# Prologue of the hand-synchronised three-pass GNN kernel: finer interleaving of the second batch's aggregation and normalisation with the first batch's second layer, and a later split of the third layer's weights

A Trainium2 kernel in raw Bass, reviewed for correctness before it was run.

## The reference

~~~python
import numpy as np
import jax
import jax.numpy as jnp
def _softmax(x, axis=-1):
    return jax.nn.softmax(x, axis=axis)
def _gelu(x):
    return jax.nn.gelu(x, approximate=True)
def _silu(x):
    return jax.nn.silu(x)
def _sigmoid(x):
    return jax.nn.sigmoid(x)
def _layernorm(x, axis=-1, eps=1e-05):
    m = jnp.mean(x, axis=axis, keepdims=True)
    v = jnp.var(x, axis=axis, keepdims=True)
    return (x - m) / jnp.sqrt(v + eps)
def _scatter_add(tgt, idx, src, axis=0):
    return tgt.at[idx].add(src)
def _segment_sum(src, seg, n):
    return jax.ops.segment_sum(src, seg, n)
kernel_name = 'mk_adj_resnorm_d2_adj_r2_34768e'
def setup_inputs(seed: int=0):
    np.random.seed(seed)
    _w = jnp.asarray
    def _rec_inputs():
        import jax
        import jax.numpy as jnp
        _gk = jax.random.key(seed)
        x = -0.0003929 + 0.9999 * jax.random.normal(jax.random.fold_in(_gk, 1), (16, 512, 256), jnp.float32)
        _w = (1.0 + jnp.arange(512, dtype=jnp.float32)) ** (-0.5)
        _w = _w / _w.mean()
        _pij = jnp.clip(0.00390625 * _w[:, None] * _w[None, :], 0.0, 1.0)
        _a = jax.random.uniform(jax.random.fold_in(_gk, 2), (16, 512, 512)) < _pij
        _a = jnp.logical_or(_a, jnp.eye(512, dtype=bool))
        _af = _a.astype(jnp.float32)
        _af = _af * jax.random.uniform(jax.random.fold_in(_gk, 3), (16, 512, 512), jnp.float32, 0.05, 1)
        adj = _af
        return (x, adj)
    x, adj = _rec_inputs()
    def _L0_gnn_setup():
        import jax, jax.numpy as jnp
        import numpy as np
        B, N, C_IN, C_OUT = (8, 2048, 256, 256)
        key = jax.random.key(seed)
        k1, k2, k3, k4 = jax.random.split(key, 4)
        node_features = jax.random.normal(k1, (B, N, C_IN), dtype=jnp.float32)
        adj_matrix = jax.random.uniform(k2, (B, N, N), dtype=jnp.float32)
        W = jax.random.normal(k3, (C_IN, C_OUT), dtype=jnp.float32) / np.sqrt(C_IN)
        b = jax.random.normal(k4, (C_OUT,), dtype=jnp.float32) * 0.01
        return {'node_features': node_features, 'adj_matrix': adj_matrix, 'W': W, 'b': b}
    _L0_gnn_all = _L0_gnn_setup()
    _L0_gnn_in = {k: v for k, v in _L0_gnn_all.items() if k in ('W', 'b')}
    del _L0_gnn_all
    def _L1_gnn_setup():
        import jax, jax.numpy as jnp
        import numpy as np
        B, N, F_IN, F_HID, F_OUT = (32, 512, 256, 256, 256)
        def _gcn_layer(x, adj, W, b):
            support = jnp.einsum('bnf,fh->bnh', x, W)
            return jnp.einsum('bnm,bmh->bnh', adj, support) + b
        key = jax.random.key(seed)
        ks = jax.random.split(key, 8)
        def xavier(k, fan_in, fan_out):
            bound = float(np.sqrt(6.0 / (fan_in + fan_out)))
            return jax.random.uniform(k, (fan_in, fan_out), jnp.float32, -bound, bound)
        return {'batch_graph': jax.random.normal(ks[0], (B, N, F_IN), jnp.float32), 'adj': jax.random.uniform(ks[1], (B, N, N), jnp.float32), 'W1': xavier(ks[2], F_IN, F_HID), 'b1': jnp.zeros((F_HID,), jnp.float32), 'W2': xavier(ks[3], F_HID, F_HID), 'b2': jnp.zeros((F_HID,), jnp.float32), 'W3': xavier(ks[4], F_HID, F_OUT), 'b3': jnp.zeros((F_OUT,), jnp.float32)}
    _L1_gnn_all = _L1_gnn_setup()
    _L1_gnn_in = {k: v for k, v in _L1_gnn_all.items() if k in ('W1', 'b1', 'W2', 'b2', 'W3', 'b3')}
    del _L1_gnn_all
    return {'x': x, 'adj': adj, 'L0_gnn_W': _L0_gnn_in['W'], 'L0_gnn_b': _L0_gnn_in['b'], 'L1_gnn_W1': _L1_gnn_in['W1'], 'L1_gnn_b1': _L1_gnn_in['b1'], 'L1_gnn_W2': _L1_gnn_in['W2'], 'L1_gnn_b2': _L1_gnn_in['b2'], 'L1_gnn_W3': _L1_gnn_in['W3'], 'L1_gnn_b3': _L1_gnn_in['b3']}
def reference(x, adj, L0_gnn_W, L0_gnn_b, L1_gnn_W1, L1_gnn_b1, L1_gnn_W2, L1_gnn_b2, L1_gnn_W3, L1_gnn_b3):
    import jax
    import jax.numpy as jnp
    def _L0_gnn_ref(node_features, adj_matrix, W, b):
        import jax, jax.numpy as jnp
        import numpy as np
        B, N, C_IN, C_OUT = (8, 2048, 256, 256)
        num_neighbours = adj_matrix.sum(axis=-1, keepdims=True)
        h = jnp.einsum('bni,io->bno', node_features, W) + b
        h = jnp.einsum('bnm,bmo->bno', adj_matrix, h)
        return h / num_neighbours
    def _L1_gnn_ref(batch_graph, adj, W1, b1, W2, b2, W3, b3):
        import jax, jax.numpy as jnp
        import numpy as np
        B, N, F_IN, F_HID, F_OUT = (32, 512, 256, 256, 256)
        def _gcn_layer(x, adj, W, b):
            support = jnp.einsum('bnf,fh->bnh', x, W)
            return jnp.einsum('bnm,bmh->bnh', adj, support) + b
        x = jax.nn.relu(_gcn_layer(batch_graph, adj, W1, b1))
        x = jax.nn.relu(_gcn_layer(x, adj, W2, b2))
        out = _gcn_layer(x, adj, W3, b3)
        return out
    x = _layernorm(x + _L0_gnn_ref(x, adj, L0_gnn_W, L0_gnn_b), axis=-1)
    x = _layernorm(x + _L1_gnn_ref(x, adj, L1_gnn_W1, L1_gnn_b1, L1_gnn_W2, L1_gnn_b2, L1_gnn_W3, L1_gnn_b3), axis=-1)
    return x
_drawn_inputs = setup_inputs
def setup_inputs(seed=0):
    import zlib
    import numpy as np
    out = dict(_drawn_inputs(seed))
    spreads = {'L1_gnn_b1': (0.0, 0.1), 'L1_gnn_b2': (0.0, 0.1), 'L1_gnn_b3': (0.0, 0.1)}
    factors = {'L0_gnn_b': 4.781}
    for name, (base, spread) in spreads.items():
        noise = np.random.default_rng([zlib.crc32(name.encode()), seed]).standard_normal(out[name].shape)
        drawn = base * np.exp(spread * noise) if base else spread * noise
        out[name] = jnp.asarray(drawn.astype(out[name].dtype))
    for name, factor in factors.items():
        out[name] = (out[name] * factor).astype(out[name].dtype)
    return out
~~~

## The kernel before

This version passed the check below.

~~~python
from contextlib import ExitStack
import concourse.bass as bass
from concourse import mybir
ALU = mybir.AluOpType
ACT = mybir.ActivationFunctionType
F32 = mybir.dt.float32
F32R = mybir.dt.float32r
P = 128
RING = 3
DMA = 16
EPS = 1e-5
ONES = 2
def build(nc, xT, x, adjT, w0, w1, w2, w3, b0, b1, b2, b3, out):
    NB = x.shape[0]
    T = x.shape[2]
    F = x.shape[3]
    KF = F // P
    N = T * P
    TURNS = (NB - 1) // RING
    assert NB == TURNS * RING + 1
    with ExitStack() as ctx:
        def sb(name, shape, dt):
            return ctx.enter_context(nc.sbuf_tensor(name, shape, dt))
        def sem(name):
            return ctx.enter_context(nc.semaphore(name))
        xT_raw = sb("xT_raw", [P, KF, N], F32)
        x_raw = sb("x_raw", [P, T, F], F32)
        adj_raw = sb("adj_raw", [P, T, N], F32)
        w_raw = sb("w_raw", [P, 4, KF, F], F32)
        b0_all = sb("b0_all", [P, F], F32)
        b3_all = sb("b3_all", [P, F], F32)
        b1_col = sb("b1_col", [P, KF], F32)
        b2_col = sb("b2_col", [P, KF], F32)
        eps_col = sb("eps_col", [P, 1], F32)
        sqrt_eps = sb("sqrt_eps", [P, 1], F32)
        def pair(name, shape):
            return sb(name + "_hi", shape, F32R), sb(name + "_lo", shape, F32R)
        w_hi, w_lo = pair("w", [P, 4, KF, F])
        xT_hi, xT_lo = pair("xT", [P, KF, N])
        adj_hi, adj_lo = pair("adj", [P, RING, T, N])
        h_hi, h_lo = pair("h", [P, T, F + ONES])
        x1_hi, x1_lo = pair("x1", [P, T, F])
        g_hi, g_lo = pair("g", [P, KF, N])
        x2_hi, x2_lo = pair("x2", [P, KF, N])
        s2_hi, s2_lo = pair("s2", [P, T, F])
        x3_hi, x3_lo = pair("x3", [P, KF, N])
        s3_hi, s3_lo = pair("s3", [P, T, F])
        xb = sb("xb", [P, T, F], F32)
        v1 = sb("v1", [P, T, F], F32)
        x1 = sb("x1", [P, T, F], F32)
        x1b = sb("x1b", [P, RING, T, F], F32)
        relu = sb("relu", [P, KF, N], F32)
        v2 = sb("v2", [P, T, F], F32)
        y = sb("y", [P, T, F], F32)
        inv_rows = sb("inv_rows", [P, T], F32)
        stats1 = sb("stats1", [P, T, 6], F32)
        stats2 = sb("stats2", [P, T, 6], F32)
        moments1 = sb("moments1", [P, T, 2], F32)
        moments2 = sb("moments2", [P, T, 2], F32)
        std1 = sb("std1", [P, T], F32)
        std2 = sb("std2", [P, T], F32)
        rstd1 = sb("rstd1", [P, T], F32)
        rstd2 = sb("rstd2", [P, T], F32)
        bank_b = [ctx.enter_context(nc.psum_tensor(f"bank_b{j}", [P, 512], F32)) for j in range(T)]
        bank_a = [ctx.enter_context(nc.psum_tensor(f"bank_a{j}", [P, 512], F32)) for j in range(T)]
        w_loaded = [sem(f"w{n}_loaded") for n in range(4)]
        b_loaded = [sem(f"b{n}_loaded") for n in range(4)]
        xT_loaded = [sem(f"xT_half{n}_loaded") for n in range(2)]
        x_loaded = sem("x_loaded")
        adj_loaded = [sem(f"adj_half{n}_loaded") for n in range(2)]
        stored = sem("stored")
        eps_set = sem("eps_set")
        ones_set = sem("ones_set")
        w_hi_ready = sem("w_hi_ready")
        w_split = sem("w_split")
        w0_hi_ready = sem("w0_hi_ready")
        w0_split = sem("w0_split")
        xT_hi_ready = sem("xT_hi_ready")
        xT_split = sem("xT_split")
        adj_hi_ready = sem("adj_hi_ready")
        adj_split = sem("adj_split")
        xb_ready = sem("xb_ready")
        p0_done = sem("p0_done")
        p1_done = sem("p1_done")
        p2_done = sem("p2_done")
        p3_done = sem("p3_done")
        p4_done = sem("p4_done")
        p5_done = sem("p5_done")
        p6_done = sem("p6_done")
        p7_done = sem("p7_done")
        h_hi_ready = sem("h_hi_ready")
        h_split = sem("h_split")
        inv_ready = sem("inv_ready")
        v1_ready = sem("v1_ready")
        stats1_ready = sem("stats1_ready")
        moments1_ready = sem("moments1_ready")
        std1_ready = sem("std1_ready")
        rstd1_ready = sem("rstd1_ready")
        x1_ready = sem("x1_ready")
        x1b_ready = sem("x1b_ready")
        x1_hi_ready = sem("x1_hi_ready")
        x1_split = sem("x1_split")
        g_hi_ready = sem("g_hi_ready")
        g_split = sem("g_split")
        x2_hi_ready = sem("x2_hi_ready")
        x2_split = sem("x2_split")
        s2_hi_ready = sem("s2_hi_ready")
        s2_split = sem("s2_split")
        x3_hi_ready = sem("x3_hi_ready")
        x3_split = sem("x3_split")
        s3_hi_ready = sem("s3_hi_ready")
        s3_split = sem("s3_split")
        v2_ready = sem("v2_ready")
        stats2_ready = sem("stats2_ready")
        moments2_ready = sem("moments2_ready")
        std2_ready = sem("std2_ready")
        rstd2_ready = sem("rstd2_ready")
        y_ready = sem("y_ready")
        def at(batch, per, n):
            turn, r = batch
            return turn * (RING * per) + (r * per + n)
        def before(batch, n=1):
            return batch[0], batch[1] - n
        def slot(batch):
            return batch[1] % RING
        FIRST, LAST = (0, 0), (TURNS - 1, RING)
        def three_passes(pe, acc, st, mv, start, stop):
            pe.matmul(acc, st[0], mv[0], start=start, stop=False)
            pe.matmul(acc, st[0], mv[1], start=False, stop=False)
            return pe.matmul(acc, st[1], mv[0], start=False, stop=stop)
        block = ctx.enter_context(nc.Block())
        @block.sync
        def _(sp):
            sp.sem_inc(stored, DMA)
            def half_of(half, n):
                return slice(half * n // 2, (half + 1) * n // 2)
            for half in range(2):
                cols = half_of(half, N)
                sp.dma_start(xT_raw[:, :, cols], xT[0, :, :, cols]).then_inc(xT_loaded[half], DMA)
            for half in range(2):
                tiles = half_of(half, T)
                sp.dma_start(adj_raw[:, tiles, :], adjT[0, :, tiles, :]).then_inc(adj_loaded[half], DMA)
            sp.dma_start(x_raw[:, :, :], x[0]).then_inc(x_loaded, DMA)
            sp.dma_start(b0_all[:, :], b0.partition_broadcast(P)).then_inc(b_loaded[0], DMA)
            sp.dma_start(b1_col[:, :], b1).then_inc(b_loaded[1], DMA)
            sp.dma_start(b2_col[:, :], b2).then_inc(b_loaded[2], DMA)
            def load(i):
                for half in range(2):
                    cols = half_of(half, N)
                    sp.wait_ge(xT_split, i * 2 + (half - 1))
                    sp.dma_start(xT_raw[:, :, cols], xT[i, :, :, cols]).then_inc(xT_loaded[half], DMA)
                sp.wait_ge(xb_ready, i * T)
                sp.dma_start(x_raw[:, :, :], x[i]).then_inc(x_loaded, DMA)
                for half in range(2):
                    tiles = half_of(half, T)
                    sp.wait_ge(adj_split, i * T + ((half + 1) * T // 2 - T))
                    sp.dma_start(adj_raw[:, tiles, :], adjT[i, :, tiles, :]).then_inc(adj_loaded[half], DMA)
            load(1)
            sp.dma_start(b3_all[:, :], b3.partition_broadcast(P)).then_inc(b_loaded[3], DMA)
            for n, w in ((1, w1), (2, w2), (3, w3)):
                sp.dma_start(w_raw[:, n, :, :], w).then_inc(w_loaded[n], DMA)
            with sp.Fori(2, NB) as i:
                load(i)
                sp.wait_ge(y_ready, (i - 1) * T)
                sp.dma_start(out[i - 2], y[:, :, :]).then_inc(stored, DMA)
            sp.wait_ge(y_ready, (NB - 1) * T)
            sp.dma_start(out[NB - 2], y[:, :, :]).then_inc(stored, DMA)
            for j in range(T):
                sp.wait_ge(y_ready, (NB - 1) * T + j + 1)
                sp.dma_start(out[NB - 1, :, j, :], y[:, j, :]).then_inc(stored, DMA)
            sp.wait_ge(stored, (1 + NB - 1 + T) * DMA)
        @block.tensor
        def _(pe):
            def xw_product(done, bank, st, n, ready):
                for j in range(T):
                    cols = slice(j * P, (j + 1) * P)
                    ready(j)
                    for k in range(KF):
                        mm = three_passes(pe, bank[j][:, 0:F], (st[0][:, k, cols], st[1][:, k, cols]),
                                          (w_hi[:, n, k, :], w_lo[:, n, k, :]), k == 0, k == KF - 1)
                    mm.then_inc(done, 1)
            def p0(nxt, reader, read):
                def ready(j):
                    if j % (T // 2) == 0:
                        pe.wait_ge(xT_split, at(nxt, 2, j // (T // 2) + 1))
                    if reader is not None:
                        pe.wait_ge(reader, at(read, T, j + 1))
                xw_product(p0_done, bank_b, (xT_hi, xT_lo), 0, ready)
            def p1(new, tiles=range(T)):
                pe.wait_ge(h_split, at(new, T, T))
                pe.wait_ge(adj_split, at(new, T, T))
                s = slot(new)
                for j in tiles:
                    cols = slice(j * P, (j + 1) * P)
                    for k in range(T):
                        mm = three_passes(pe, bank_b[j][:, 0:F + ONES],
                                          (adj_hi[:, s, k, cols], adj_lo[:, s, k, cols]),
                                          (h_hi[:, k, :], h_lo[:, k, :]), k == 0, k == T - 1)
                    mm.then_inc(p1_done, 1)
            def adj_product_T(batch, done, banks, st, split):
                s = slot(batch)
                for f in range(KF):
                    cols = slice(f * P, (f + 1) * P)
                    for k in range(T):
                        if f == 0:
                            pe.wait_ge(split, at(batch, T, k + 1))
                        mm = three_passes(pe, banks[f][:, :], (st[0][:, k, cols], st[1][:, k, cols]),
                                          (adj_hi[:, s, k, :], adj_lo[:, s, k, :]), k == 0, k == T - 1)
                    mm.then_inc(done, 1)
            def p2(new):
                adj_product_T(new, p2_done, bank_a[2:4], (x1_hi, x1_lo), x1_split)
            def p3(new):
                pe.wait_ge(g_split, at(new, KF, KF))
                for f in range(KF):
                    cols = slice(f * P, (f + 1) * P)
                    for k in range(KF):
                        mm = three_passes(pe, bank_a[f][:, :], (w_hi[:, 1, k, cols], w_lo[:, 1, k, cols]),
                                          (g_hi[:, k, :], g_lo[:, k, :]), k == 0, k == KF - 1)
                    mm.then_inc(p3_done, 1)
            def p4(old):
                pe.wait_ge(x2_split, at(old, KF, KF))
                xw_product(p4_done, bank_a, (x2_hi, x2_lo), 2, lambda j: None)
            def p5(old):
                pe.wait_ge(s2_split, at(old, T, T))
                adj_product_T(old, p5_done, bank_a[0:2], (s2_hi, s2_lo), s2_split)
            def p6(old, reader, read):
                pe.wait_ge(x3_split, at(old, KF, KF))
                xw_product(p6_done, bank_b, (x3_hi, x3_lo), 3,
                           lambda j: pe.wait_ge(reader, at(read, T, j + 1)))
            def p7(old, tiles=range(T)):
                pe.wait_ge(s3_split, at(old, T, T))
                s = slot(old)
                for j in tiles:
                    cols = slice(j * P, (j + 1) * P)
                    for k in range(T):
                        mm = three_passes(pe, bank_b[j][:, 0:F],
                                          (adj_hi[:, s, k, cols], adj_lo[:, s, k, cols]),
                                          (s3_hi[:, k, :], s3_lo[:, k, :]), k == 0, k == T - 1)
                    mm.then_inc(p7_done, 1)
            def step(new):
                old, nxt = before(new), before(new, -1)
                p5(old)
                p2(new)
                p6(old, v1_ready, new)
                p3(new)
                p7(old)
                p0(nxt, v2_ready, old)
                p4(new)
                p1(nxt)
            pe.wait_ge(w0_split, 1)
            p0(FIRST, None, None)
            pe.wait_ge(ones_set, 2 * T)
            p1(FIRST)
            second = before(FIRST, -1)
            p0(second, v1_ready, FIRST)
            p2(FIRST)
            p1(second, range(0, 2))
            pe.wait_ge(w_split, 1)
            p3(FIRST)
            p1(second, range(2, T))
            pe.wait_ge(w_split, 3)
            p4(FIRST)
            with pe.Fori(0, TURNS - 1) as turn:
                for r in range(1, RING + 1):
                    step((turn, r))
            for r in range(1, RING):
                step((TURNS - 1, r))
            old = before(LAST)
            p5(old)
            p2(LAST)
            p6(old, v1_ready, LAST)
            p3(LAST)
            p7(old, range(0, 2))
            p4(LAST)
            p7(old, range(2, 3))
            p5(LAST)
            p7(old, range(3, T))
            p6(LAST, v2_ready, old)
            p7(LAST)
        @block.scalar
        def _(act):
            def copy_hi(dst, src):
                return act.activation(dst, src, ACT.Copy)
            def split_w(n):
                act.wait_ge(w_loaded[n], DMA)
                copy_hi(w_hi[:, n, :, :], w_raw[:, n, :, :]).then_inc(w_hi_ready, 1)
            def split_xT(nxt, half):
                cols = slice(half * N // 2, (half + 1) * N // 2)
                act.wait_ge(xT_loaded[half], at(nxt, DMA, DMA))
                if nxt is not FIRST:
                    act.wait_ge(p0_done, at(nxt, T, 0))
                copy_hi(xT_hi[:, :, cols], xT_raw[:, :, cols]).then_inc(xT_hi_ready, 1)
            def split_adj(nxt, k):
                if k % (T // 2) == 0:
                    act.wait_ge(adj_loaded[k // (T // 2)], at(nxt, DMA, DMA))
                copy_hi(adj_hi[:, slot(nxt), k, :], adj_raw[:, k, :]).then_inc(adj_hi_ready, 1)
            def h(new):
                for j in range(T):
                    act.wait_ge(p0_done, at(new, T, j + 1))
                    copy_hi(h_hi[:, j, 0:F], bank_b[j][:, 0:F]).then_inc(h_hi_ready, 1)
            def s2(old):
                for j in range(T):
                    act.wait_ge(p4_done, at(old, T, j + 1))
                    copy_hi(s2_hi[:, j, :], bank_a[j][:, 0:F]).then_inc(s2_hi_ready, 1)
            def s3(old):
                for j in range(T):
                    act.wait_ge(p6_done, at(old, T, j + 1))
                    copy_hi(s3_hi[:, j, :], bank_b[j][:, 0:F]).then_inc(s3_hi_ready, 1)
            def std_1(new, j):
                act.wait_ge(moments1_ready, at(new, T, j + 1))
                act.activation(std1[:, j:j + 1], moments1[:, j, 1:2], ACT.Sqrt,
                               bias=eps_col[:, :]).then_inc(std1_ready, 1)
            def x1_split_hi(new, j):
                act.wait_ge(x1_ready, at(new, T, j + 1))
                copy_hi(x1_hi[:, j, :], x1[:, j, :]).then_inc(x1_hi_ready, 1)
            def norm1(new, turns=range(T + 1)):
                for j in turns:
                    if j < T:
                        std_1(new, j)
                    if j >= 1:
                        x1_split_hi(new, j - 1)
            def g(new, f):
                act.wait_ge(p2_done, at(new, KF, f + 1))
                copy_hi(g_hi[:, f, :], bank_a[2 + f][:, :]).then_inc(g_hi_ready, 1)
            def relu_split(done, batch, f, bias, hi, ready):
                act.wait_ge(done, at(batch, KF, f + 1))
                act.activation(relu[:, f, :], bank_a[f][:, :], ACT.Relu, bias=bias[:, f:f + 1])
                act.activation(hi[:, f, :], bank_a[f][:, :], ACT.Relu,
                               bias=bias[:, f:f + 1]).then_inc(ready, 1)
            def x2(new, f):
                if f == 0 and new is not FIRST:
                    act.wait_ge(x3_split, at(before(new), KF, KF))
                relu_split(p3_done, new, f, b1_col, x2_hi, x2_hi_ready)
            def x3(old, f):
                if f == 0:
                    act.wait_ge(x2_split, at(old, KF, KF))
                relu_split(p5_done, old, f, b2_col, x3_hi, x3_hi_ready)
            def norm2(old, tiles=range(T)):
                for j in tiles:
                    act.wait_ge(moments2_ready, at(old, T, j + 1))
                    act.activation(std2[:, j:j + 1], moments2[:, j, 1:2], ACT.Sqrt,
                                   bias=eps_col[:, :]).then_inc(std2_ready, 1)
            def step(new, last=False):
                old, nxt = before(new), before(new, -1)
                if not last:
                    split_adj(nxt, 0)
                x3(old, 0)
                if not last:
                    split_adj(nxt, 1)
                    split_adj(nxt, 2)
                x3(old, 1)
                if not last:
                    split_adj(nxt, 3)
                g(new, 0)
                if not last:
                    split_xT(nxt, 0)
                    split_xT(nxt, 1)
                g(new, 1)
                s3(old)
                x2(new, 0)
                x2(new, 1)
                if not last:
                    norm2(old)
                    h(nxt)
                    s2(new)
                    norm1(nxt)
            act.dma_start(w_raw[:, 0, :, :], w0).then_inc(w_loaded[0], DMA)
            act.wait_ge(eps_set, 1)
            act.activation(sqrt_eps[:, :], eps_col[:, :], ACT.Sqrt)
            second = before(FIRST, -1)
            split_xT(FIRST, 0)
            split_xT(FIRST, 1)
            for k in range(T):
                split_adj(FIRST, k)
            h(FIRST)
            split_xT(second, 0)
            split_xT(second, 1)
            norm1(FIRST)
            split_w(1)
            h(second)
            for k in range(T):
                split_adj(second, k)
            g(FIRST, 0)
            g(FIRST, 1)
            split_w(2)
            split_w(3)
            norm1(second, range(0, 2))
            act.wait_ge(b_loaded[1], DMA)
            act.wait_ge(b_loaded[2], DMA)
            x2(FIRST, 0)
            x2(FIRST, 1)
            norm1(second, range(2, T + 1))
            s2(FIRST)
            with act.Fori(0, TURNS - 1) as turn:
                for r in range(1, RING + 1):
                    step((turn, r))
            for r in range(1, RING + 1):
                step((TURNS - 1, r), last=r == RING)
            norm2(before(LAST), range(0, 2))
            s2(LAST)
            norm2(before(LAST), range(2, 3))
            x3(LAST, 0)
            x3(LAST, 1)
            norm2(before(LAST), range(3, T))
            s3(LAST)
            norm2(LAST)
        @block.vector
        def _(dve):
            def sub_hi(lo, full, hi):
                return dve.tensor_tensor(lo, full, hi.bitcast(F32), ALU.subtract)
            def split_w(n):
                dve.wait_ge(w_hi_ready, n)
                sub_hi(w_lo[:, n, :, :], w_raw[:, n, :, :], w_hi[:, n, :, :]).then_inc(w_split, 1)
            def split_xT(nxt, half):
                cols = slice(half * N // 2, (half + 1) * N // 2)
                dve.wait_ge(xT_hi_ready, at(nxt, 2, half + 1))
                sub_hi(xT_lo[:, :, cols], xT_raw[:, :, cols], xT_hi[:, :, cols]).then_inc(xT_split, 1)
            def split_adj(nxt, k):
                s = slot(nxt)
                dve.wait_ge(adj_hi_ready, at(nxt, T, k + 1))
                sub_hi(adj_lo[:, s, k, :], adj_raw[:, k, :], adj_hi[:, s, k, :]).then_inc(adj_split, 1)
            def h(new):
                for j in range(T):
                    dve.wait_ge(h_hi_ready, at(new, T, j + 1))
                    sub_hi(h_lo[:, j, 0:F], bank_b[j][:, 0:F], h_hi[:, j, 0:F]).then_inc(h_split, 1)
            def s2(old):
                for j in range(T):
                    dve.wait_ge(s2_hi_ready, at(old, T, j + 1))
                    sub_hi(s2_lo[:, j, :], bank_a[j][:, 0:F], s2_hi[:, j, :]).then_inc(s2_split, 1)
            def s3(old):
                for j in range(T):
                    dve.wait_ge(s3_hi_ready, at(old, T, j + 1))
                    sub_hi(s3_lo[:, j, :], bank_b[j][:, 0:F], s3_hi[:, j, :]).then_inc(s3_split, 1)
            def norm1(new, turns=range(T + 2)):
                for j in turns:
                    a, b, c = j, j - 1, j - 2
                    if a == 0:
                        dve.wait_ge(xb_ready, at(new, T, T))
                        if new is not FIRST:
                            dve.wait_ge(x1b_ready, at(new, T, 0))
                    if a < T:
                        dve.wait_ge(p1_done, at(new, T, a + 1))
                        dve.reciprocal(inv_rows[:, a:a + 1], bank_b[a][:, F:F + 1]).then_inc(inv_ready, 1)
                    if 0 <= b < T:
                        dve.wait_ge(std1_ready, at(new, T, b + 1))
                        dve.reciprocal(rstd1[:, b:b + 1], std1[:, b:b + 1]).then_inc(rstd1_ready, 1)
                    if a < T:
                        dve.wait_ge(inv_ready, at(new, T, a + 1))
                        dve.scalar_tensor_tensor(v1[:, a, :], bank_b[a][:, 0:F], inv_rows[:, a:a + 1], xb[:, a, :],
                                                 ALU.mult, ALU.add).then_inc(v1_ready, 1)
                    if 0 <= b < T:
                        dve.wait_ge(rstd1_ready, at(new, T, b + 1))
                        dve.tensor_scalar(x1[:, b, :], v1[:, b, :], moments1[:, b, 0:1], rstd1[:, b:b + 1],
                                          ALU.subtract, ALU.mult).then_inc(x1_ready, 1)
                    if a < T:
                        dve.wait_ge(v1_ready, at(new, T, a + 1))
                        dve.bn_stats(stats1[:, a, :], v1[:, a, :]).then_inc(stats1_ready, 1)
                    if 0 <= c < T:
                        dve.wait_ge(x1_hi_ready, at(new, T, c + 1))
                        sub_hi(x1_lo[:, c, :], x1[:, c, :], x1_hi[:, c, :]).then_inc(x1_split, 1)
                    if a < T:
                        dve.wait_ge(eps_set, 1)
                        dve.wait_ge(stats1_ready, at(new, T, a + 1))
                        dve.bn_aggr(moments1[:, a, :], stats1[:, a, :]).then_inc(moments1_ready, 1)
            def g(new, f):
                dve.wait_ge(g_hi_ready, at(new, KF, f + 1))
                sub_hi(g_lo[:, f, :], bank_a[2 + f][:, :], g_hi[:, f, :]).then_inc(g_split, 1)
            def x2(new, f):
                dve.wait_ge(x2_hi_ready, at(new, KF, f + 1))
                sub_hi(x2_lo[:, f, :], relu[:, f, :], x2_hi[:, f, :]).then_inc(x2_split, 1)
            def x3(old, f):
                dve.wait_ge(x3_hi_ready, at(old, KF, f + 1))
                sub_hi(x3_lo[:, f, :], relu[:, f, :], x3_hi[:, f, :]).then_inc(x3_split, 1)
            def norm2(old, turns=range(T + 1)):
                for j in turns:
                    a, b = j, j - 1
                    if a == 0:
                        dve.wait_ge(x1b_ready, at(old, T, T))
                        dve.wait_ge(stored, at(old, DMA, DMA))
                    if a < T:
                        dve.wait_ge(p7_done, at(old, T, a + 1))
                        dve.tensor_tensor(v2[:, a, :], bank_b[a][:, 0:F], x1b[:, slot(old), a, :],
                                          ALU.add).then_inc(v2_ready, 1)
                    if b >= 0:
                        dve.wait_ge(std2_ready, at(old, T, b + 1))
                        dve.reciprocal(rstd2[:, b:b + 1], std2[:, b:b + 1]).then_inc(rstd2_ready, 1)
                    if a < T:
                        dve.wait_ge(v2_ready, at(old, T, a + 1))
                        dve.bn_stats(stats2[:, a, :], v2[:, a, :]).then_inc(stats2_ready, 1)
                    if b >= 0:
                        dve.wait_ge(rstd2_ready, at(old, T, b + 1))
                        dve.tensor_scalar(y[:, b, :], v2[:, b, :], moments2[:, b, 0:1], rstd2[:, b:b + 1],
                                          ALU.subtract, ALU.mult).then_inc(y_ready, 1)
                    if a < T:
                        dve.wait_ge(eps_set, 1)
                        dve.wait_ge(stats2_ready, at(old, T, a + 1))
                        dve.bn_aggr(moments2[:, a, :], stats2[:, a, :]).then_inc(moments2_ready, 1)
            def step(new, last=False):
                old, nxt = before(new), before(new, -1)
                if not last:
                    split_adj(nxt, 0)
                x3(old, 0)
                if not last:
                    split_adj(nxt, 1)
                    split_adj(nxt, 2)
                x3(old, 1)
                if not last:
                    split_adj(nxt, 3)
                g(new, 0)
                if not last:
                    split_xT(nxt, 0)
                    split_xT(nxt, 1)
                g(new, 1)
                s3(old)
                x2(new, 0)
                x2(new, 1)
                if not last:
                    norm2(old)
                    h(nxt)
                    s2(new)
                    norm1(nxt)
            dve.memset(eps_col[:, :], EPS).then_inc(eps_set, 1)
            for j in range(T):
                dve.memset(h_hi[:, j, F:F + ONES].bitcast(F32), 1.0).then_inc(ones_set, 1)
                dve.memset(h_lo[:, j, F:F + ONES].bitcast(F32), 0.0).then_inc(ones_set, 1)
            dve.wait_ge(w_loaded[0], DMA)
            dve.tensor_copy(w_hi[:, 0, :, :], w_raw[:, 0, :, :]).then_inc(w0_hi_ready, 1)
            dve.wait_ge(w0_hi_ready, 1)
            sub_hi(w_lo[:, 0, :, :], w_raw[:, 0, :, :], w_hi[:, 0, :, :]).then_inc(w0_split, 1)
            second = before(FIRST, -1)
            split_xT(FIRST, 0)
            split_xT(FIRST, 1)
            for k in range(T):
                split_adj(FIRST, k)
            h(FIRST)
            split_xT(second, 0)
            split_xT(second, 1)
            norm1(FIRST)
            split_w(1)
            h(second)
            for k in range(T):
                split_adj(second, k)
            g(FIRST, 0)
            g(FIRST, 1)
            split_w(2)
            split_w(3)
            norm1(second, range(0, 2))
            x2(FIRST, 0)
            x2(FIRST, 1)
            norm1(second, range(2, T + 2))
            s2(FIRST)
            with dve.Fori(0, TURNS - 1) as turn:
                for r in range(1, RING + 1):
                    step((turn, r))
            for r in range(1, RING + 1):
                step((TURNS - 1, r), last=r == RING)
            norm2(before(LAST), range(0, 2))
            s2(LAST)
            norm2(before(LAST), range(2, 3))
            x3(LAST, 0)
            x3(LAST, 1)
            norm2(before(LAST), range(3, T + 1))
            s3(LAST)
            norm2(LAST)
        @block.gpsimd
        def _(pool):
            def add_b0(batch):
                pool.wait_ge(x_loaded, at(batch, DMA, DMA))
                for j in range(T):
                    if batch is not FIRST:
                        pool.wait_ge(v1_ready, at(batch, T, j + 1 - T))
                    pool.tensor_tensor(xb[:, j, :], x_raw[:, j, :], b0_all[:, :], ALU.add).then_inc(xb_ready, 1)
            def add_b3(batch):
                for j in range(T):
                    pool.wait_ge(x1_ready, at(batch, T, j + 1))
                    pool.tensor_tensor(x1b[:, slot(batch), j, :], x1[:, j, :], b3_all[:, :],
                                       ALU.add).then_inc(x1b_ready, 1)
            pool.wait_ge(b_loaded[0], DMA)
            add_b0(FIRST)
            pool.wait_ge(b_loaded[3], DMA)
            add_b3(FIRST)
            with pool.Fori(0, TURNS) as turn:
                for r in range(1, RING + 1):
                    add_b0((turn, r))
                    add_b3((turn, r))
def kernel(**inputs):
    import numpy as np
    import concourse.bacc as bacc
    from concourse.bass_utils import run_bass_kernel_spmd
    x = np.asarray(inputs["x"])
    adj = np.asarray(inputs["adj"])
    NB, N, F = x.shape
    T, KF = N // P, F // P
    arrays = {
        "xT": x.reshape(NB, P, T, KF, P).transpose(0, 4, 3, 2, 1).reshape(NB, P, KF, N),
        "x": x.reshape(NB, P, T, F),
        "adjT": adj.reshape(NB, P, T, P, T).transpose(0, 3, 4, 2, 1).reshape(NB, P, T, N),
    }
    for n, name in enumerate(("L0_gnn_W", "L1_gnn_W1", "L1_gnn_W2", "L1_gnn_W3")):
        arrays[f"w{n}"] = np.asarray(inputs[name]).reshape(KF, P, F).transpose(1, 0, 2)
    arrays["b0"] = np.asarray(inputs["L0_gnn_b"])
    arrays["b1"] = np.asarray(inputs["L1_gnn_b1"]).reshape(KF, P).T
    arrays["b2"] = np.asarray(inputs["L1_gnn_b2"]).reshape(KF, P).T
    arrays["b3"] = np.asarray(inputs["L1_gnn_b3"])
    arrays = {f"in_{k}": np.ascontiguousarray(a) for k, a in arrays.items()}
    nc = bacc.Bacc("TRN2", target_bir_lowering=False, num_devices=1)
    args = [nc.dram_tensor(k, a.shape, mybir.dt.from_np(a.dtype), kind="ExternalInput").ap()
            for k, a in arrays.items()]
    y = nc.dram_tensor("out_y", (NB, P, T, F), F32, kind="ExternalOutput").ap()
    build(nc, *args, y)
    r = run_bass_kernel_spmd(nc, [arrays], core_ids=[0])
    return r.results[0]["out_y"].reshape(NB, N, F)
~~~

## The change

The prologue before the steady loop is rearranged so that the tensor engine has work while the scalar and vector engines finish each stage. The second batch's first aggregation is issued in pieces of one, two and one tiles around the first batch's `p3` and `p4`. The `w3` split moves behind `s2(FIRST)`, so `p4` needs only the first two layer weights. ScalarE and VectorE take the same new order, and the loop body and the tail stay as they were.

~~~diff
--- before.py
+++ after.py
@@ -253,14 +253,16 @@
             p1(FIRST)
             second = before(FIRST, -1)
             p0(second, v1_ready, FIRST)
             p2(FIRST)
-            p1(second, range(0, 2))
+            p1(second, range(0, 1))
             pe.wait_ge(w_split, 1)
             p3(FIRST)
-            p1(second, range(2, T))
+            p1(second, range(1, 3))
+            pe.wait_ge(w_split, 2)
+            p4(FIRST)
+            p1(second, range(3, T))
             pe.wait_ge(w_split, 3)
-            p4(FIRST)
             with pe.Fori(0, TURNS - 1) as turn:
                 for r in range(1, RING + 1):
                     step((turn, r))
             for r in range(1, RING):
@@ -382,16 +384,17 @@
                 split_adj(second, k)
             g(FIRST, 0)
             g(FIRST, 1)
             split_w(2)
-            split_w(3)
-            norm1(second, range(0, 2))
+            norm1(second, range(0, 1))
             act.wait_ge(b_loaded[1], DMA)
             act.wait_ge(b_loaded[2], DMA)
             x2(FIRST, 0)
             x2(FIRST, 1)
-            norm1(second, range(2, T + 1))
+            norm1(second, range(1, 3))
             s2(FIRST)
+            split_w(3)
+            norm1(second, range(3, T + 1))
             with act.Fori(0, TURNS - 1) as turn:
                 for r in range(1, RING + 1):
                     step((turn, r))
             for r in range(1, RING + 1):
@@ -542,14 +545,15 @@
                 split_adj(second, k)
             g(FIRST, 0)
             g(FIRST, 1)
             split_w(2)
-            split_w(3)
-            norm1(second, range(0, 2))
+            norm1(second, range(0, 1))
             x2(FIRST, 0)
             x2(FIRST, 1)
-            norm1(second, range(2, T + 2))
+            norm1(second, range(1, 3))
             s2(FIRST)
+            split_w(3)
+            norm1(second, range(3, T + 2))
             with dve.Fori(0, TURNS - 1) as turn:
                 for r in range(1, RING + 1):
                     step((turn, r))
             for r in range(1, RING + 1):
~~~

## The check

The check is the build for the chip, then a run in the instruction-level simulator with its race detector on. The run must end, and the outputs must be finite and agree with the reference within bounds. The ways it can end:

A. it passes
B. a data race: two accesses to the same memory (SBUF, PSUM or DRAM) that nothing orders, a PSUM bank conflict among them
C. a semaphore race: a wait that different increments can meet, or an increment or clear that is not ordered with a wait and can change what the wait sees
D. deadlock or hang: instructions wait on each other for ever, whether the build finds the cycle, the simulator stops, or the run times out
E. NaN or inf turns up in an output or on the way
F. wrong values: finite, but they differ from the reference by more than the check allows
G. a read of memory that was never written or still holds another tile's data, or an access out of bounds
H. the build refuses the kernel: no space, an operand or instruction that the hardware rules do not allow, or a check of the builder such as low-precision accumulation
I. the chip stops the program with an error

## The review, before the run

With NB=16, T=4, KF=2 and RING=3, FIRST is (0,0) and second is (0,1). Only the prologue's order changes, so the questions are engine order, semaphore counts and bank reuse.

**Coverage of the pieces.** PE runs `p1(second)` over tiles 0, 1–2 and 3, so `p1_done` goes 5, 6–7, 8. ScalarE runs turns 0, 1–2 and 3–4. VectorE runs turns 0, 1–2 and 3–5. No turn is lost or repeated, and the totals at loop entry are as before.

**Deadlock, walked across the engines.**
- PE tile 0 needs `h_split` 8 and `adj_split` 8, both finished before `g(FIRST)`.
- VectorE turn 0 needs `p1_done` 5, `xb_ready` 8 and `x1b_ready` 4. Pool supplies the last two from FIRST's `x1_ready` and `v1_ready`. ScalarE's `std_1(second, 0)` then needs `moments1_ready` 5.
- `p3` needs `w_split` 1 and `g_split` 2. `x2(FIRST)` on ScalarE and VectorE follows `p3_done`, giving `x2_split` 2.
- VectorE turn 1 needs `p1_done` 6 and `std1_ready` 5, both available. It yields `x1_ready` 5 and `moments1_ready` 6.
- VectorE turn 2 needs `p1_done` 7, `std1_ready` 6 and `x1_hi_ready` 5. ScalarE's turn 1 issues both of the latter, and its own waits are `moments1_ready` 6 and `x1_ready` 5.
- ScalarE turn 2 needs `moments1_ready` 7 and `x1_ready` 6, both from VectorE turn 2.
- PE `p4` needs `w_split` 2, issued by VectorE before turn 0, and `x2_split` 2. `s2` follows on both engines.
- `split_w(3)` waits only for its load and `w_hi_ready` 3. PE's tile 3 waits for nothing from `s2`.
- VectorE turn 3 needs `p1_done` 8, `std1_ready` 7 and `x1_hi_ready` 6. ScalarE produced the last two before `s2`. Turns 4 and 5 alternate as in the old order. No cycle exists.

**Weight semaphores.** ScalarE alone increments `w_hi_ready`, in order 1, 2, 3. VectorE alone increments `w_split`. `p4` reads `w[2]` after `pe.wait_ge(w_split, 2)`. The first use of `w[3]` is `p6` in the loop, behind `pe.wait_ge(w_split, 3)`.

**PSUM `bank_a`.** `p4(FIRST)` overwrites banks 0–1, which `x2` read, and `x2_split` 2 covers both relu reads. It overwrites banks 2–3, which `g` read, and `p3` already waited for `g_split` 2. In the first loop step, `p5` waits for `s2_split` 4. This protects banks 0–1 for `p5` and banks 2–3 for the following `p2`.

**PSUM `bank_b`.** Tile 3 of `p1(second)` is now written after `p4`. The last readers of `bank_b[3]` were `h(second)` on both engines, covered by `h_split` 8. Concurrent VectorE reads touch banks 1–2. `p6` overwrites each bank only after `v1_ready` 5..8.

**SBUF reuse.**
- `x1_hi`/`x1_lo` of second: both engines passed `g(FIRST)`, hence `p2_done`, so `p2(FIRST)` has finished reading.
- `x1`: VectorE waited for `x1b_ready` 4 in turn 0, and ScalarE's earlier reads are covered by `x1_hi_ready`.
- `h_hi`/`h_lo`: read later than before by tile 3, but `h(nxt)` needs `p0_done` of the next batch, which PE issues after it.
- `relu`: the loop's `x3(FIRST, 0)` still waits for `x2_split` 2.
- `x2_hi`/`x2_lo`: `x2((0,1))` waits for `x3_split` 2, behind `p5`, which follows `p4(FIRST)` on PE.
- `s2_hi`/`s2_lo`: first written here, with no earlier reader.

**Same-engine hazards.** The waits inside `norm1` (`inv_ready`, `v1_ready`, `stats1_ready`, `rstd1_ready`, `std1_ready`) travel with their turns.

**Loads.** `w3` is queued on SP after `load(1)`. That needs only FIRST's splits and `xb_ready` 4, so the later split cannot block it.

**Numerics, shapes and build rules.** No operand, dtype or accumulation flag changes.

The place deserving least trust is `s2(FIRST)` inside the second batch's `norm1`. ScalarE and VectorE must have exchanged exactly through turn 2 there, and they have.

A 94%, B 2%, C 1%, D 2%, E 0%, F 0.5%, G 0.25%, H 0.25%, I 0%.

Forecast: A.

## The result

The version passed the check.

## Which parts matter

Each of these was run through the same check:

- the change without its part at lines 257 to 262 (from `p1(second, range(0, 2))`) of the kernel before: deadlocked ("DeadlockException: Deadlock detected! / simulate(): machine quiescent with 25 timeline(s) still parked — deadlock: /   core 0 I-2063: parked on SemWait { wait: SyncWait { sync_type: semaphore, id: 129, ant_name: Some("p4_done"), wait_mode: sem_ge_imm, wait_value: Some(1), wait_reg: None }, receive_overhead_ns: 8 }")
- the change without its part at lines 386 to 387 (from `split_w(3)`) of the kernel before: deadlocked ("DeadlockException: Deadlock detected! / simulate(): machine quiescent with 50 timeline(s) still parked — deadlock: /   core 0 I-2052: parked on SemWait { wait: SyncWait { sync_type: semaphore, id: 138, ant_name: Some("moments1_ready"), wait_mode: sem_ge_imm, wait_value: Some(6), wait_reg: None }, receive_overhead_ns: 8 }")
- the change without its part at lines 392 to 394 (from `norm1(second, range(2, T + 1))`) of the kernel before: deadlocked ("DeadlockException: Deadlock detected! / simulate(): machine quiescent with 20 timeline(s) still parked — deadlock: /   core 0 I-2058: parked on SemWait { wait: SyncWait { sync_type: semaphore, id: 138, ant_name: Some("moments1_ready"), wait_mode: sem_ge_imm, wait_value: Some(7), wait_reg: None }, receive_overhead_ns: 8 }")

## Why

The change reorders the prologue on three engines. It holds because the three new orders agree at every exchange, and because the weight waits on PE were moved with them. Values below use T=4 and KF=2; `second` is (0, 1), so its per-tile counts start at 5.

**`p4(FIRST)` against the split of `w3`.** ScalarE and VectorE now run `s2(FIRST)` before `split_w(3)`. PE must therefore reach `p4(FIRST)` without needing the third increment of `w_split`. The new line `pe.wait_ge(w_split, 2)` allows that, since VectorE issues increment 2 in `split_w(2)`, before any turn of `norm1(second)`. `pe.wait_ge(w_split, 3)` now stands after `p4(FIRST)` and before the loop, whose `p6` is the first use of `w[3]`.

The run with PE's old order decides this. There PE waits for `w_split` 3 and only then issues `p4(FIRST)`. ScalarE waits in `s2(FIRST)` for `p4_done` 1, with `split_w(3)` behind it. VectorE waits in its own `s2(FIRST)` for ScalarE's `s2_hi_ready`, also with `split_w(3)` behind it. The cycle closes, and the tool reports a wait on `p4_done` of value 1.

**Turn 0 alone before `x2(FIRST)`.** VectorE runs turn 0, then `x2`, then turn 1, which ends by issuing `moments1_ready` 6. ScalarE must not ask for that value before its own `x2`. With the old ScalarE lines `split_w(3)` and `norm1(second, range(0, 2))` kept, `std_1(second, 1)` waits for `moments1_ready` 6. VectorE stands earlier, in `x2(FIRST, 0)`, waiting for `x2_hi_ready` 1, which ScalarE issues only after that wait. The tool reports exactly `moments1_ready` of value 6. The repeated `split_w(3)` and repeated turn 1 in that version lie behind the stop.

**Turns 1 and 2 before `s2(FIRST)`.** VectorE's turn 2 waits for `std1_ready` 6 and later for `x1_hi_ready` 5. Both come from ScalarE's turn 1. With the old `norm1(second, range(2, T + 1))` kept after the new `range(0, 1)`, ScalarE skips turn 1. It goes straight to `std_1(second, 2)` and waits for `moments1_ready` 7. VectorE has finished turn 1 but stops in turn 2 at `std1_ready` 6, before the `bn_aggr` that would issue 7. The tool reports `moments1_ready` of value 7.

**Banks and buffers.** `p4(FIRST)` overwrites all four `bank_a` banks. `pe.wait_ge(x2_split, at(old, KF, KF))` covers the relu reads of banks 0 and 1. `p3` had already waited for `g_split` 2, which covers banks 2 and 3. The late tile 3 of `p1(second)` writes `bank_b[3]`, whose last readers finished by `h_split` 8. In the loop, `p6` overwrites each `bank_b` bank only after its `v1_ready`. `h_hi` and `h_lo` are read later than before, but `h(nxt)` needs a `p0` that PE issues after that read. The race detector reported nothing on the full version.

**Not settled.** No run leaves out a VectorE part alone. By the code, VectorE's old `split_w(3)` kept before turn 0 should stop at `w_hi_ready` 3, and its old `norm1(second, range(2, T + 2))` kept after the new `range(0, 1)` should stop at `std1_ready` 6 (neither run). A wait of 1 in place of `pe.wait_ge(w_split, 2)` is also not run; `x2_split` 2 comes after `split_w(2)` on VectorE and might hide that slip. No timing is shown, so any gain from the interleaving is unproven.

## On a chip

The Trainium skill's page on PSUM says that two engines on one bank and quadrant at the same moment raise an error and can corrupt data, so the `bank_a` and `bank_b` reuse rests on the semaphore waits in the code also holding at the chip's own timing. Whether the new order shortens the prologue on a chip rests on nothing shown.

## The review in hindsight

The forecast was right. The deciding step was the walk across the engines, which matched each turn's waits to a value already issued: "VectorE turn 2 needs `p1_done` 7, `std1_ready` 6 and `x1_hi_ready` 5. ScalarE's turn 1 issues both of the latter". The run that skips ScalarE's turn 1 stops at this exchange.

The review also placed `w_split` 2 "issued by VectorE before turn 0" and kept `w_split` 3 for the loop. The run with PE's old order confirms that the wait for 3 cannot stand before `p4(FIRST)`. Its place of least trust, `s2(FIRST)` inside `norm1`, borders two of the three failing variants. The third fails at `x2(FIRST)`, which the walk covered by giving both engines turn 0 alone before it. No real flaw shows in the steps.

## What to carry to other kernels

When work is reordered on several engines with hand-placed semaphores, write the new order of each engine side by side and check every wait against what its producer has issued by that point. Splitting a per-tile handshake at different turns on two engines can deadlock, as the run with ScalarE's old `range(0, 2)` shows, and so can a dropped turn, as the run with its old `range(2, T + 1)` shows. When a producing step moves later, look for any wait on the moved increment that stands ahead of work the producer now waits for; the run with PE's old `w_split` wait shows the cycle.
